# A change to a kernel

A Trainium2 kernel in Tile for eight cores. Each change is traced through the code before it is run; then its result is given, and at the end why.

## The inputs

From the reference program:

~~~python
kernel_name = 'mk_prb_d1_jaxref_r4_0041d0'
~~~

The reference program's inputs, by name, type and shape, before any split over the cores:

~~~text
L0_attn_x: bfloat16 [4, 2048, 256]
L0_attn_w_q: bfloat16 [256, 256]
L0_attn_w_k: bfloat16 [256, 256]
L0_attn_w_v: bfloat16 [256, 256]
L0_attn_w_o: bfloat16 [256, 256]
L0_ffn_weight: bfloat16 [256, 256]
L0_ffn_bias: bfloat16 [256]
L0_ffn_delta_w: bfloat16 [256, 8]
L0_ffn_delta_act: bfloat16 [1]
~~~

## The kernel

This version passes the check below.

~~~python
import math
import concourse.bass as bass
import concourse.tile as tile
from concourse import mybir
from concourse.libnrt import (
    TRN2_NUM_CORES_PER_NODE,
    PhysicalAddress,
    get_dma_mask_from_physical,
    logical_to_physical_core_id,
)
F32 = mybir.dt.float32
BF16 = mybir.dt.bfloat16
I16 = mybir.dt.int16
I32 = mybir.dt.int32
ALU = mybir.AluOpType
ACTF = mybir.ActivationFunctionType
AX = mybir.AxisListType
N_CORES = 8
HEADS, HD, D = 16, 16, 256
BANK = "bank"
TWO_ONES = 1.0 + 0x3F80 / 2.0**23
TWO_MINUS_ONES = -1.0 - 0xBF80 / 2.0**23
PAYLOAD = 4 * D
SUM_FLOOR = 3e-31
OWN = 1024
NKT = 16
NHG = 4
LN2 = math.log(2.0)
QSCALE = 0.25 * 128.0 / LN2
EXP_SCALE = LN2 / 128.0
MARGIN = 70.0
SHIFTS = (0, 43, 85)
Y_BIAS = 16045.7606
A_CYCLE = (3, 2)
def plan_groups():
    groups = []
    for b in range(8):
        items = [(kt, h) for kt in range(16) for h in range(4)]
        on_dve = [0] * 4
        for i in range(18):
            n = A_CYCLE[i % 2] + (2 if i == 17 else 1)
            chunk, items = items[:n], items[n:]
            dve = []
            while len(dve) < n - A_CYCLE[i % 2]:
                dve.append(min((it for it in chunk if it not in dve), key=lambda it: on_dve[it[1]]))
                on_dve[dve[-1][1]] += 1
            groups.append([b, [it for it in chunk if it not in dve], dve, i == 17])
        assert not items
    return groups
def input_shard_spec():
    return {"L0_attn_x": (("core_a", "core_b"), None, None)}
def kernel(tc, ins, outs):
    nc = tc.nc
    out = outs[0]
    xf = ins["L0_attn_x"][:, :, :].flatten_outer_dims()
    pid = nc.sync.partition_id()
    cst = tc.alloc_tile_pool(name="cst", bufs=1)
    wrk = tc.alloc_tile_pool(name="wrk", bufs=3)
    pp = tc.alloc_tile_pool(name="pp", bufs=8)
    pd = tc.alloc_tile_pool(name="pd", bufs=5)
    pools = [pd, pp, wrk, cst]
    ps = {"early": tc.alloc_tile_pool(name="ps_early", bufs=6, space=bass.MemoryType.PSUM)}
    def misc_ps(shape, dtype=F32):
        if "early" in ps:
            return ps["early"].tile(shape, dtype, tag="m", name="misc")
        return ps["d"].tile(shape, dtype, tag="d", name="misc")
    x_sb = cst.tile([128, 16, D], BF16, name="x_sb")
    own0 = nc.sync.snap((pid % 2) * OWN)
    oth0 = nc.sync.snap(OWN - (pid % 2) * OWN)
    for g in range(4):
        base = own0 if g < 2 else oth0
        rows = xf[bass.ds(base + (g % 2) * 512, 512), :]
        nc.sync.dma_start(
            out=x_sb[:, g * 4 : g * 4 + 4, :],
            in_=rows.rearrange("(t p) d -> p t d", p=128),
        )
    wraw = {}
    for nm in ("w_k", "w_q", "w_v", "w_o"):
        t = cst.tile([128, 2, D], BF16, name=nm)
        (nc.scalar if nm in ("w_k", "w_q") else nc.sync).dma_start(out=t[:], in_=ins["L0_attn_" + nm][:, :].rearrange("(c p) i -> p c i", p=128))
        wraw[nm] = t
    nc.scalar.preload_act_table_set("natural_log_exp_and_others")
    wf_raw = cst.tile([128, 2, D], BF16, name="wf_raw")
    nc.sync.dma_start(out=wf_raw[:], in_=ins["L0_ffn_weight"][:, :].rearrange("(c p) i -> p c i", p=128))
    dwa = cst.tile([128, 17], BF16, name="dwa")
    nc.sync.dma_start(out=dwa[:, 0:16].rearrange("p (c b) -> p c b", c=2),
                      in_=ins["L0_ffn_delta_w"][:, :].rearrange("(c p) i -> p c i", p=128))
    nc.sync.dma_start(out=dwa[:, 16:17],
                      in_=ins["L0_ffn_delta_act"][:].rearrange("(a i) -> a i", a=1).to_broadcast([128, 1]))
    bias_sb = cst.tile([1, D], BF16, name="bias_sb")
    nc.sync.dma_start(out=bias_sb[:], in_=ins["L0_ffn_bias"][:].rearrange("(a i) -> a i", a=1))
    ones_f = cst.tile([128, 128], F32, name="ones_f")
    nc.vector.memset(ones_f[:], 1.0)
    id_f = cst.tile([128, 128], F32, name="id_f")
    ident = cst.tile([128, 128], BF16, name="ident")
    for dst in (ident, id_f):
        nc.gpsimd.affine_select(out=dst[:], in_=ones_f[:], compare_op=ALU.is_equal, fill=0.0, base=0,
                                pattern=[[-1, 128]], channel_multiplier=1)
    eps_t = cst.tile([128, 1], F32, name="eps_t")
    nc.vector.memset(eps_t[:], 1e-5)
    tiny_t = cst.tile([128, 1], F32, name="tiny_t")
    nc.vector.memset(tiny_t[:], 1e-18)
    ones512 = cst.tile([1, 128], BF16, name="ones512")
    zeros = cst.tile([128, 32], BF16, name="zeros")
    v_sb = cst.tile([128, NKT, HEADS, 32], BF16, name="v_sb")
    qts = [cst.tile([128, OWN], BF16, name=f"qt{h}") for h in range(NHG)]
    kts = [cst.tile([128, 2 * OWN], BF16, name=f"kt{h}") for h in range(NHG)]
    head_sum = cst.tile([128, 8], BF16, name="head_sum")
    head_f = cst.tile([128, 8], F32, name="head_f")
    head_rows = cst.tile([128, 2, 16], BF16, name="head_rows")
    nc.vector.memset(head_rows[:], 0.0)
    for hg in range(NHG):
        (nc.vector if hg < 2 else nc.gpsimd).memset(kts[hg][:].bitcast(F32), TWO_MINUS_ONES)
        nc.gpsimd.memset(qts[hg][:].bitcast(F32), 0.0)
    nc.gpsimd.memset(ones512[:], 1.0)
    nc.gpsimd.memset(zeros[:], 0.0)
    v_words = v_sb[:].rearrange("p k h d -> p (k h d)").bitcast(F32).rearrange("p (k d) -> p k d", d=16)
    nc.gpsimd.memset(v_words[:, :, 8:16], TWO_ONES)
    mv = cst.tile([128, 16, 2], F32, name="mv")
    rstd = cst.tile([128, 16], F32, name="rstd")
    nbias = cst.tile([128, 16], F32, name="nbias")
    xt = cst.tile([128, 2, 2048], BF16, name="xt")
    def bn(g):
        sts = []
        for t in range(4 * g, 4 * g + 4):
            sts.append(wrk.tile([128, 6], F32, tag="bn", name="st", bufs=8))
            nc.vector.bn_stats(sts[-1][:], x_sb[:, t, :])
        for t in range(4):
            nc.vector.bn_aggr(mv[:, 4 * g + t, :], sts[t][:])
    xns = {}
    def rstds(g):
        sl = slice(4 * g, 4 * g + 4)
        lnv = wrk.tile([128, 4], F32, tag="lnv", name="lnv")
        nc.scalar.activation(lnv[:], mv[:, sl, 1], ACTF.Ln, bias=eps_t[:])
        nc.scalar.activation(rstd[:, sl], lnv[:], ACTF.Exp, scale=-0.5)
    def normalize(g):
        sl = slice(4 * g, 4 * g + 4)
        nc.vector.scalar_tensor_tensor(nbias[:, sl], mv[:, sl, 0], -1.0, rstd[:, sl], op0=ALU.mult, op1=ALU.mult)
        xns[g] = wrk.tile([128, 4, D], BF16, tag="xn", name="xn_bf", bufs=2)
        for t in range(4 * g, 4 * g + 4):
            eng = nc.vector if t % 4 < 3 else nc.gpsimd
            eng.tensor_scalar(xns[g][:, t - 4 * g, :], x_sb[:, t, :], rstd[:, t : t + 1], nbias[:, t : t + 1],
                              op0=ALU.mult, op1=ALU.add)
    own_rstd = cst.tile([128, 8], F32, name="own_rstd")
    own_nbias = cst.tile([128, 8], F32, name="own_nbias")
    warm_ps = ps["early"].tile([128, 512], F32, tag="warm", name="warm_ps", bufs=1)
    def warm(n):
        for _ in range(n):
            nc.tensor.matmul(warm_ps[:], lhsT=qts[0][:, 0:128], rhs=qts[0][:, 512:1024], start=True, stop=True)
    def put_heads():
        nc.vector.tensor_reduce(head_f[:], id_f[:].rearrange("p (h d) -> p h d", h=8), axis=AX.X, op=ALU.add)
        nc.vector.tensor_copy(head_sum[:], head_f[:])
        for half in range(2):
            nc.vector.tensor_copy(head_rows[:, half, 8 * half : 8 * half + 8], head_f[:])
    def transpose_x(g):
        tp = misc_ps([128, 2, 512], BF16)
        for i in range(4):
            for fc in range(2):
                nc.tensor.transpose(tp[:, fc, i * 128 : (i + 1) * 128],
                                    xns[g][:, i, fc * 128 : (fc + 1) * 128], ident[:])
        nc.scalar.copy(xt[:, :, g * 512 : (g + 1) * 512], tp[:])
    def transpose_w(src):
        tp = misc_ps([128, 2, D], BF16)
        for fc in range(2):
            for c in range(2):
                nc.tensor.transpose(tp[:, fc, c * 128 : (c + 1) * 128], src[:, c, fc * 128 : (fc + 1) * 128], ident[:])
        return tp
    def simple_t(nm):
        t = cst.tile([128, 2, D], BF16, name=nm + "t")
        nc.scalar.copy(t[:], transpose_w(wraw[nm])[:])
        return t
    ktc = cst.tile([128, 2, 2 * OWN], BF16, name="ktc")
    qtc = cst.tile([128, 2, OWN], BF16, name="qtc")
    k2 = ps["early"].tile([128, 16, HEADS], F32, tag="k2", name="k2", bufs=1)
    def proj(w, dst, half, m, scale, eng="act"):
        pt = misc_ps([128, 512])
        sl = slice(m * 512, (m + 1) * 512)
        for fc in range(2):
            nc.tensor.matmul(pt[:], lhsT=w[:, fc, half * 128 : (half + 1) * 128], rhs=xt[:, fc, sl], start=fc == 0,
                             stop=fc == 1)
        if eng == "act":
            nc.scalar.mul(dst[:, half, sl], pt[:], scale)
        else:
            nc.vector.tensor_scalar_mul(dst[:, half, sl], pt[:], scale)
    def squares(src, half, m, eng):
        sq = wrk.tile([128, 512], BF16, tag="sq", name="sq", bufs=4)
        part_of = src[:, half, m * 512 : (m + 1) * 512]
        eng.tensor_mul(sq[:], part_of, part_of)
        return sq
    def norms_k(m, eng):
        sqs = [squares(ktc, half, m, eng) for half in range(2)]
        yield
        for half in range(2):
            for t in range(4):
                nc.tensor.matmul(k2[:, 4 * m + t, 8 * half : 8 * half + 8], lhsT=sqs[half][:, t * 128 : (t + 1) * 128],
                                 rhs=head_sum[:], start=True, stop=True)
        yield
    q_len = cst.tile([16, OWN], F32, name="q_len")
    def norms_q(m, eng):
        sqs = [squares(qtc, half, m, eng) for half in range(2)]
        yield
        ps = misc_ps([16, 512])
        for half in range(2):
            nc.tensor.matmul(ps[:], lhsT=head_rows[:, half, :], rhs=sqs[half][:], start=half == 0, stop=half == 1)
        yield
        row = q_len[:, m * 512 : (m + 1) * 512]
        nc.scalar.activation(row, ps[:], ACTF.Ln, bias=tiny_t[0:16])
        nc.scalar.activation(row, row, ACTF.Exp, scale=0.5)
        yield
    def spread(dst, src, hg, cols):
        for h in range(4):
            lo = 64 * (hg % 2) + 16 * h
            nc.sync.dma_start(out=dst[hg][32 * h : 32 * h + 16, cols], in_=src[lo : lo + 16, hg // 2, cols])
    srow = cst.tile([16, OWN], BF16, name="srow")
    k_len = cst.tile([16, 1], F32, name="k_len")
    def k_longest():
        kmx = cst.tile([128, HEADS], F32, name="kmx")
        nc.vector.tensor_reduce(kmx[:], k2[:].rearrange("p t h -> p h t"), axis=AX.X, op=ALU.max)
        tp = misc_ps([16, 128])
        nc.tensor.transpose(tp[:], kmx[:], id_f[:])
        yield
        nc.vector.tensor_reduce(k_len[:], tp[:], axis=AX.X, op=ALU.max)
        nc.scalar.activation(k_len[:], k_len[:], ACTF.Ln, bias=tiny_t[0:16])
        nc.scalar.activation(k_len[:], k_len[:], ACTF.Exp, scale=0.5)
        yield
    def put_shifts(qb):
        sl = slice(qb * 512, (qb + 1) * 512)
        for hg in range(NHG):
            nc.sync.dma_start(out=qts[hg][16:128:32, sl], in_=srow[4 * hg : 4 * hg + 4, sl])
    def shifts(qb):
        sl = slice(qb * 512, (qb + 1) * 512)
        nc.vector.tensor_scalar(srow[:, sl], q_len[:, sl], k_len[:], -4.0 * MARGIN * QSCALE, op0=ALU.mult, op1=ALU.add)
        put_shifts(qb)
    def proj_v(k2, eng):
        pt = misc_ps([128, 2, D])
        for i in range(2):
            kt = 2 * k2 + i
            for fc in range(2):
                nc.tensor.matmul(pt[:, i, :], lhsT=xt[:, fc, kt * 128 : (kt + 1) * 128], rhs=wvt[:, fc, :],
                                 start=fc == 0, stop=fc == 1)
        src = pt[:].rearrange("p k (h d) -> p (k h) d", h=HEADS)
        dst = v_sb[:, 2 * k2 : 2 * k2 + 2, :, 0:16].rearrange("p k h d -> p (k h) d")
        if eng == "act":
            nc.scalar.copy(dst, src)
        else:
            nc.vector.tensor_copy(dst, src)
    groups = plan_groups()
    d_items = sorted({it for g in groups for it in g[2]})
    v_x = cst.tile([128, len(d_items), 2, NHG, 32], BF16, name="v_x")
    def scaled_v(n):
        kt, h = d_items[n]
        for z in range(2):
            nc.gpsimd.tensor_scalar(v_x[:, n, z, :, :], v_sb[:, kt, h:HEADS:4, :],
                                    2.0 ** (-SHIFTS[z + 1] / 128.0), 0.0, op0=ALU.mult, op1=ALU.add)
    every = cst.tile([128, N_CORES, PAYLOAD], BF16, name="every")
    scaled = every[:].rearrange("p r c -> p (r c)").bitcast(F32)
    wft = cst.tile([128, 2, D], BF16, name="wft")
    xq_t = cst.tile([128, 2, OWN], BF16, name="xq_t")
    fac = cst.tile([128, 17], F32, name="fac")
    amax = cst.tile([128, 5, 16], F32, name="amax")
    sc = cst.tile([128, 5, 16], F32, name="sc")
    inv = cst.tile([128, 5, 16], F32, name="inv")
    n_u = 2 * D
    def factors():
        a = cst.tile([128, 17], F32, name="fac_t")
        nc.vector.tensor_scalar(a[:], dwa[:], 8.0, -8.0, op0=ALU.min, op1=ALU.max)
        nc.scalar.activation(a[:], a[:], ACTF.Exp, scale=8.0)
        yield
        nc.vector.tensor_scalar_add(a[:], a[:], 1.0)
        nc.vector.reciprocal(a[:], a[:])
        nc.vector.tensor_scalar(a[:], a[:], -LN2, 0.5 * LN2, op0=ALU.mult, op1=ALU.add)
        nc.scalar.activation(fac[:], a[:], ACTF.Exp)
        yield
    def unit(u):
        return scaled[:, u * n_u : (u + 1) * n_u]
    def blocks3(ap):
        return ap.rearrange("p (b k) -> p b k", k=32)
    wf3 = wf_raw[:].rearrange("p c (b k) -> p (c b) k", k=32)
    def ffn_scales():
        nc.vector.tensor_reduce(amax[:, 4, :], wf3, axis=AX.X, op=ALU.max, apply_absolute_value=True)
        for u in range(4):
            for i in range(2):
                t = 2 * u + i
                nc.gpsimd.tensor_scalar(unit(u)[:, i * D : (i + 1) * D], x_sb[:, t, :], own_rstd[:, t : t + 1],
                                        own_nbias[:, t : t + 1], op0=ALU.mult, op1=ALU.add)
            yield 3
            nc.vector.tensor_reduce(amax[:, u, :], blocks3(unit(u)), axis=AX.X, op=ALU.max, apply_absolute_value=True)
            yield
        nc.vector.tensor_scalar_max(amax[:], amax[:], 1e-30)
        yield
        nc.vector.tensor_single_scalar(amax[:].bitcast(I32), amax[:].bitcast(I32), 0x7F800000, op=ALU.bitwise_and)
        yield
        nc.vector.tensor_scalar_mul(sc[:], amax[:], 0.25)
        yield
        nc.vector.tensor_mul(sc[:, 4, :], sc[:, 4, :], fac[:, 0:16])
        yield
        nc.vector.reciprocal(inv[:], sc[:])
        yield
        nc.vector.tensor_scalar(inv[:, 0:4, :], inv[:, 0:4, :], ifac[:], 0.0, op0=ALU.mult, op1=ALU.add)
        yield
        nc.vector.tensor_scalar_mul(sc[:, 4, :], sc[:, 4, :], fac[:, 16:17])
        yield
    def ffn_unit(u):
        xs = unit(u)
        nc.gpsimd.tensor_mul(blocks3(xs), wf3 if u == 4 else blocks3(xs),
                             inv[:, u, :].unsqueeze(2).to_broadcast([128, 16, 32]))
        yield 3
        nc.vector.tensor_scalar(xs, xs, 6.0, -6.0, op0=ALU.min, op1=ALU.max)
        yield
        mg = wrk.tile([128, n_u], I32, tag="mg", name="mg", bufs=2)
        nc.vector.tensor_single_scalar(mg[:], xs.bitcast(I32), 0x7F800000, op=ALU.bitwise_and)
        yield
        nc.vector.tensor_scalar(mg[:].bitcast(F32), mg[:].bitcast(F32), 1.0, 1.5 * 2.0**22, op0=ALU.max, op1=ALU.mult)
        nc.gpsimd.tensor_add(xs, xs, mg[:].bitcast(F32))
        yield 2
        nc.gpsimd.tensor_sub(xs, xs, mg[:].bitcast(F32))
        yield
        xq = wrk.tile([128, 2, D], BF16, tag="xq", name="xq", bufs=2)
        nc.gpsimd.tensor_mul(blocks3(xq[:].rearrange("p c d -> p (c d)")), blocks3(xs),
                             sc[:, u, :].unsqueeze(2).to_broadcast([128, 16, 32]))
        yield 3
        yield BANK
        dst = wft[:] if u == 4 else xq_t[:, :, u * n_u // 2 : (u + 1) * n_u // 2]
        nc.vector.tensor_copy(dst, transpose_w(xq)[:])
        yield
    E = mybir.EngineType
    region = tc.manual_schedule(engines={E.PE, E.Activation, E.DVE})
    region.__enter__()
    pool, dve = nc.gpsimd, nc.vector
    nk = [norms_k(0, pool), norms_k(1, pool), norms_k(2, dve), norms_k(3, dve)]
    nq = [norms_q(0, pool), norms_q(1, dve)]
    bn(0)
    rstds(0)
    bn(1)
    warm(5)
    wkf = simple_t("w_k")
    wqf = simple_t("w_q")
    normalize(0)
    rstds(1)
    bn(2)
    wvt = simple_t("w_v")
    warm(8)
    transpose_x(0)
    normalize(1)
    for half in range(2):
        proj(wkf, ktc, half, 0, 1.0)
    next(nk[0])
    warm(2)
    rstds(2)
    bn(3)
    transpose_x(1)
    proj_v(0, "act")
    normalize(2)
    rstds(3)
    for half in range(2):
        proj(wkf, ktc, half, 1, 1.0)
    next(nk[1])
    transpose_x(2)
    normalize(3)
    for dst, src in ((own_rstd, rstd), (own_nbias, nbias)):
        nc.vector.tensor_copy(dst[:], src[:, 0:8])
    put_heads()
    proj_v(1, "dve")
    transpose_x(3)
    next(nk[0])
    for half in range(2):
        proj(wkf, ktc, half, 2, 1.0, "dve")
    for half in range(2):
        proj(wqf, qtc, half, 0, QSCALE)
    next(nq[0])
    spread(qts, qtc, 0, slice(0, 512))
    next(nk[1])
    for half in range(2):
        proj(wkf, ktc, half, 3, 1.0)
    spread(kts, ktc, 0, slice(0, 2 * OWN))
    next(nk[2])
    proj_v(2, "dve")
    next(nk[2])
    next(nk[3])
    next(nq[0])
    for half in range(2):
        proj(wqf, qtc, half, 1, QSCALE)
    next(nq[0])
    next(nk[3])
    kl = k_longest()
    next(kl)
    proj_v(3, "dve")
    next(kl)
    proj_v(4, "dve")
    shifts(0)
    spread(qts, qtc, 1, slice(0, OWN))
    spread(kts, ktc, 1, slice(0, 2 * OWN))
    next(nq[1])
    proj_v(5, "act")
    next(nq[1])
    fa = factors()
    next(fa)
    proj_v(6, "dve")
    proj_v(7, "act")
    next(nq[1])
    next(fa)
    ifac = cst.tile([128, 1], F32, name="ifac")
    nc.vector.reciprocal(ifac[:], fac[:, 16:17])
    for hg in range(2, NHG):
        spread(qts, qtc, hg, slice(0, OWN))
        spread(kts, ktc, hg, slice(0, 2 * OWN))
    spread(qts, qtc, 0, slice(512, OWN))
    wot = cst.tile([128, 2, D], BF16, name="w_ot")
    for n in range(len(d_items)):
        scaled_v(n)
    ps.pop("early").release()
    ps["a"] = tc.alloc_tile_pool(name="ps_a", bufs=1, space=bass.MemoryType.PSUM)
    ps["d"] = tc.alloc_tile_pool(name="ps_d", bufs=2, space=bass.MemoryType.PSUM)
    ps["o"] = tc.alloc_tile_pool(name="ps_o", bufs=1, space=bass.MemoryType.PSUM)
    pools[:0] = [ps["o"], ps["d"], ps["a"]]
    recips = cst.tile([128, 8, 4, 4], F32, name="recips")
    lsum = cst.tile([128, 8, 4, 4], F32, name="lsum")
    attn = [cst.tile([128, 4, D], BF16, name=f"attn{qb}") for qb in range(2)]
    a_ps, d_ps = {}, {}
    o_tiles = {}
    pv_queue = []
    pv_state = {"blk": 0, "done": 0}
    d_state = {"y": None, "items": []}
    def qk(ps_ap, b, kt, h):
        qb, hg = b // NHG, b % NHG
        r = slice(32 * h, 32 * h + 32)
        nc.tensor.matmul(ps_ap, lhsT=kts[hg][r, kt * 128 : (kt + 1) * 128],
                         rhs=qts[hg][r, qb * 512 : (qb + 1) * 512], start=True, stop=True)
    def emit_qk(g, again=0):
        b, ah, dh, _ = groups[g]
        t = ps["a"].tile([128, A_CYCLE[g % 2], 512], F32, tag=f"a{g % 2}", name="s_a")
        a_ps[g] = t
        for _ in range(1 + again):
            for i, (kt, h) in enumerate(ah):
                qk(t[:, i, :], b, kt, h)
        d_ps[g] = []
        for kt, h in dh:
            d_ps[g].append(ps["d"].tile([128, 512], F32, tag="d", name="s_d"))
            qk(d_ps[g][-1][:], b, kt, h)
    def flush_d(g, b):
        y, its = d_state["y"], d_state["items"]
        if not its:
            return
        hg, n = b % NHG, len(its)
        nc.vector.tensor_single_scalar(y[1][:, 0:n, :], y[0][:, 0:n, :], SHIFTS[1], op=ALU.add)
        nc.gpsimd.tensor_scalar(y[2][:, 0:n, :], y[0][:, 0:n, :], 1.0, float(SHIFTS[2]), op0=ALU.mult, op1=ALU.add)
        for z, lag in enumerate((1, 2, 5 if b < 7 else 3)):
            for k, (kt, h) in enumerate(its):
                v = v_sb[:, kt, 4 * hg + h, :] if z == 0 else v_x[:, d_items.index((kt, h)), z - 1, hg, :]
                pv_queue.append((g + lag, b, h, v, y[z][:, k, :].bitcast(BF16)))
        d_state["items"] = []
    def emit_d(g):
        b, _, dh, last = groups[g]
        for it, t in zip(dh, d_ps.pop(g)):
            if not d_state["items"]:
                d_state["y"] = [pd.tile([128, 2, 512], I16, tag=f"y{z}", name=f"y{z}") for z in range(3)]
            n = len(d_state["items"])
            d_state["items"].append(it)
            nc.vector.tensor_scalar(d_state["y"][0][:, n, :], t[:], Y_BIAS, 0.0, op0=ALU.add, op1=ALU.max)
            if len(d_state["items"]) == 2:
                flush_d(g, b)
        if last:
            flush_d(g, b)
    def emit_exp(g):
        b, ah, _, _ = groups[g]
        hg, n = b % NHG, len(ah)
        pt = pp.tile([128, n, 512], BF16, tag=f"p{A_CYCLE[g % 2]}", name="pt", bufs=4)
        nc.scalar.activation(pt[:], a_ps.pop(g)[:, 0:n, :], ACTF.Exp, scale=EXP_SCALE)
        for i, (kt, h) in enumerate(ah):
            pv_queue.append((g + 1, b, h, v_sb[:, kt, 4 * hg + h, :], pt[:, i, :]))
    def pv_total(b, h):
        return NKT + 2 * sum(it[1] == h for g in groups if g[0] == b for it in g[2])
    def emit_pv(g, limit, pad):
        b = pv_state["blk"]
        if b not in o_tiles:
            o_tiles[b] = [ps["o"].tile([128, 512], F32, tag="o", name="o_acc"), [0] * 4]
        o, done = o_tiles[b]
        ready = [[x for x in pv_queue if x[0] <= g and x[1] == b and x[2] == h] for h in range(4)]
        left = [pv_total(b, h) - done[h] for h in range(4)]
        finishing = all(len(ready[h]) == left[h] for h in range(4))
        n = max(left) if finishing else min(limit, min(len(r) for r in ready))
        if not finishing:
            n = min([n] + [x - 1 for x in left])
        for k in range(n):
            for h in range(4):
                if k >= len(ready[h]):
                    continue
                x = ready[h][k]
                pv_queue.remove(x)
                done[h] += 1
                nc.tensor.matmul(o[32 * h : 32 * h + 32, :], lhsT=x[3], rhs=x[4], start=done[h] == 1,
                                 stop=done[h] == pv_total(b, h))
        if not finishing:
            for k in range(limit - n if pad and min(done) > 0 else 0):
                for h in range(4):
                    nc.tensor.matmul(o[32 * h : 32 * h + 32, :], lhsT=zeros[:], rhs=xt[:, 0, 0:512], start=False, stop=False)
            return False
        pv_state["blk"] = b + 1
        return True
    def norm_copy(b):
        osb = wrk.tile([128, 512], BF16, tag="osb", name="osb", bufs=2)
        nc.vector.tensor_copy(osb[:], o_tiles[b][0][:])
        return osb
    def norm_rest(b, osb):
        qb, hg = b // NHG, b % NHG
        del o_tiles[b]
        nt = misc_ps([128, 4, 4, 17])
        pick = ident[:].rearrange("p (h d) -> p h d", h=4)[:, :, 0:17]
        for c in range(4):
            nc.tensor.matmul(nt[:, c, :, :], lhsT=osb[:, c * 128 : (c + 1) * 128], rhs=pick, start=True, stop=True)
        nc.vector.tensor_scalar_max(lsum[:, b, :, :], nt[:, :, :, 16], 1e-36)
        nc.vector.reciprocal(recips[:, b, :, :], lsum[:, b, :, :])
        nc.vector.tensor_mul(
            attn[qb][:, :, 4 * hg * HD : (4 * hg + 4) * HD].rearrange("p c (a b) -> p c a b", a=4),
            nt[:, :, :, 0:16], recips[:, b, :, :].unsqueeze(3).to_broadcast([128, 4, 4, 16]))
    mine = [cst.tile([128, PAYLOAD], BF16, name=f"mine{qb}") for qb in range(2)]
    low_mine = cst.tile([128, 8], BF16, name="low_mine")
    low_all = cst.tile([128, N_CORES, 8], BF16, name="low_all")
    nc.gpsimd.memset(low_mine[:], 1.0)
    out_v = out[:, :, :].flatten_outer_dims().rearrange("(r q c p) d -> q p r c d", r=N_CORES, q=2, c=4, p=128)
    part = cst.tile([128, 8, D], F32, name="part")
    def ffn_part(t):
        ps = misc_ps([128, D])
        for fc in range(2):
            nc.tensor.matmul(ps[:], lhsT=xq_t[:, fc, t * 128 : (t + 1) * 128], rhs=wft[:, fc, :], start=fc == 0, stop=False)
        nc.tensor.matmul(ps[:], lhsT=ones512[:], rhs=bias_sb[:], start=False, stop=True)
        nc.vector.tensor_add(part[:, t, :], ps[:], x_sb[:, t, :])
    def out_tiles(qb):
        tp = misc_ps([128, 4, 2, 128], BF16)
        for c in range(4):
            for fc in range(2):
                nc.tensor.transpose(tp[:, c, fc, :], attn[qb][:, c, fc * 128 : (fc + 1) * 128], ident[:])
        at = wrk.tile([128, 4, 2, 128], BF16, tag="at", name="at", bufs=2)
        nc.vector.tensor_copy(at[:], tp[:])
        yield 2
        for c2 in range(2):
            yield BANK
            ps = misc_ps([128, 2, D])
            for i in range(2):
                for fc in range(2):
                    nc.tensor.matmul(ps[:, i, :], lhsT=at[:, 2 * c2 + i, fc, :], rhs=wot[:, fc, :], start=fc == 0,
                                     stop=fc == 1)
            nc.vector.tensor_add(rows(qb, c2), ps[:], part[:, 4 * qb + 2 * c2 : 4 * qb + 2 * c2 + 2, :])
            yield 2
    def rows(qb, c2):
        return mine[qb][:, 2 * c2 * D : 2 * (c2 + 1) * D].rearrange("p (c d) -> p c d", c=2)
    def out_start():
        tp = misc_ps([128, 4, 2, 128], BF16)
        for c in range(4):
            nc.tensor.transpose(tp[:, c, 0, :], attn[1][:, c, 0:128], ident[:])
            nc.tensor.transpose(tp[0:64, c, 1, :], attn[1][:, c, 128:192], ident[:])
        at = wrk.tile([128, 4, 2, 128], BF16, tag="at", name="at", bufs=2)
        nc.vector.tensor_copy(at[:, :, 0, :], tp[:, :, 0, :])
        nc.vector.tensor_copy(at[0:64, :, 1, :], tp[0:64, :, 1, :])
        yield 2
        for c2 in range(2):
            yield BANK
            ps = misc_ps([128, 2, D])
            for i in range(2):
                c = 2 * c2 + i
                nc.tensor.matmul(ps[:, i, :], lhsT=at[:, c, 0, :], rhs=wot[:, 0, :], start=True, stop=False)
                nc.tensor.matmul(ps[:, i, :], lhsT=at[0:64, c, 1, :], rhs=wot[0:64, 1, :], start=False, stop=True)
            two = part[:, 4 + 2 * c2 : 6 + 2 * c2, :]
            nc.vector.tensor_add(two, two, ps[:])
            yield 2
    def out_end():
        tp = misc_ps([128, 4, 128], BF16)
        for c in range(4):
            nc.tensor.transpose(tp[:, c, :], attn[1][:, c, 128:256], ident[:])
        at = wrk.tile([128, 4, 128], BF16, tag="at2", name="at2", bufs=1)
        nc.vector.tensor_copy(at[64:128, :, :], tp[64:128, :, :])
        for c2 in range(2):
            ps = misc_ps([128, 2, D])
            for i in range(2):
                nc.tensor.matmul(ps[:, i, :], lhsT=at[64:128, 2 * c2 + i, :], rhs=wot[64:128, 1, :], start=True, stop=True)
            nc.vector.tensor_add(rows(1, c2), ps[:], part[:, 4 + 2 * c2 : 6 + 2 * c2, :])
    def send(qb):
        with tc.collective(replica_groups=[list(range(N_CORES))], shared_outs=[every[:]], sems=2) as cc:
            halves = (slice(0, 2 * D), slice(2 * D, PAYLOAD))
            incs = [cc.remote_dma_broadcast_einops(every[:, :, half], mine[qb][:, half], remote_sem=recv,
                                                   repeat="R p f -> S p R f")
                    for half, recv in zip(halves, cc.sems)]
            for c2 in range(2):
                cc.wait_inc(cc.sems[c2], incs[c2], acquire=[every[:, :, halves[c2]]])
                for c in (2 * c2, 2 * c2 + 1):
                    nc.sync.dma_start(out=out_v[qb][:, :, c, :], in_=every[:, :, c * D : (c + 1) * D])
    def send_to_first():
        halves = (slice(0, 2 * D), slice(2 * D, 4 * D))
        node = TRN2_NUM_CORES_PER_NODE
        routes = []
        for parity in range(2):
            phys = [logical_to_physical_core_id(k, parity) for k in range(node)]
            routes.append({phys[k]: (k % N_CORES, phys[k - k % N_CORES]) for k in range(node)})
        alike = routes[0] == routes[1]
        with tc.collective(replica_groups=[list(range(N_CORES))], shared_outs=[every[:], low_all[:]], sems=3) as cc:
            inc = cc.remote_dma_broadcast_einops(low_all[:], low_mine[:], remote_sem=cc.sems[2], repeat="R p f -> S p R f")
            for arm in tc.SwitchCoreId([mybir.EngineType.Pool, mybir.EngineType.SP], n=node if alike else 4 * node):
                route = routes[arm.node_id_4 & 1]
                rank, first = route[arm.pa.phys]
                if rank > 0:
                    pa = PhysicalAddress.from_phys(first)
                    mask = get_dma_mask_from_physical(arm.pa.phys, first)
                    for half, sem in zip(halves, cc.sems):
                        cc.remote_dma(every[:, rank, half], mine[1][:, half], remote_sem=sem, pid=pa.pnc,
                                      routing_id=arm.pa.rid, dma_engine_mask=mask)
                else:
                    nc.sync.dma_start(out=out_v[1][:, 0, :, :], in_=mine[1][:].rearrange("p (c d) -> p c d", c=4))
                    peers = [ph for ph, (rk, to) in route.items() if to == first and rk > 0]
                    total = sum(get_dma_mask_from_physical(ph, first).bit_count() for ph in peers)
                    for c2 in range(2):
                        cc.wait_inc(cc.sems[c2], total, acquire=[every[:, :, halves[c2]]])
                        for c in (2 * c2, 2 * c2 + 1):
                            nc.sync.dma_start(out=out_v[1][:, 1:, c, :], in_=every[:, 1:, c * D : (c + 1) * D])
            cc.wait_inc(cc.sems[2], inc, acquire=[low_all[:]])
    norm_done = [False]
    norm_blocks = [0]
    sent = [False]
    def side_early():
        yield 6
        shifts(1)
        yield BANK, 4
        nc.vector.tensor_copy(wot[:], transpose_w(wraw["w_o"])[:])
        yield
    def side_ffn():
        yield 4
        yield from ffn_scales()
        chains.append([side_units(0, 2, 4), None, 0])
        yield from side_units(1, 3)
        while len(chains) > 1:
            yield
        for t in range(8):
            yield BANK
            ffn_part(t)
            yield 2
        while not norm_done[0]:
            yield
        yield BANK
        yield from out_tiles(0)
        send(0)
        sent[0] = True
        while norm_blocks[0] < 7:
            yield
        yield BANK
        yield from out_start()
    def side_units(*us):
        for u in us:
            yield from ffn_unit(u)
    chains = [[side_early(), None, 0], [side_ffn(), None, 0]]
    def side_ready(g, bank):
        for c in chains:
            if g >= c[2] and (bank or c[1] != BANK):
                return c
        return None
    def side_step(g, bank):
        for i, c in enumerate(chains):
            if g >= c[2] and (bank or c[1] != BANK):
                chains.append(chains.pop(i))
                try:
                    c[1] = next(c[0])
                except StopIteration:
                    chains.remove(c)
                    return
                c[2] = g + c[1] if isinstance(c[1], int) else g + 1
                return
    ng = len(groups)
    if True:
        emit_qk(0)
        emit_d(0)
        finished = None
        for g in range(ng + 8):
            if g < ng:
                emit_exp(g)
            if g + 1 < ng:
                emit_qk(g + 1, 1 if g < 4 or (finished is not None and finished[2] == g - 1) else 0)
                emit_d(g + 1)
            bank = g + 1 >= ng or len(groups[g + 1][2]) < 2
            if finished is not None and finished[2] < g - 1 and bank:
                norm_rest(*finished[:2])
                norm_blocks[0] += 1
                norm_done[0] = norm_blocks[0] >= NHG
                finished = None
                bank = False
            side = side_ready(g, bank)
            if pv_state["blk"] < 2 * NHG and emit_pv(g, 2, side is None or side[1] != BANK):
                blk = pv_state["blk"] - 1
                finished = (blk, norm_copy(blk), g)
            if g < ng:
                side_step(g, bank)
        assert not pv_queue and finished is None and sent[0]
        for _ in chains[0][0] if chains else ():
            pass
        nc.vector.tensor_reduce(low_mine[:, 0:1], lsum[:].rearrange("p b c h -> p (b c h)"), axis=AX.X, op=ALU.min)
        out_end()
    region.__exit__(None, None, None)
    send_to_first()
    low = wrk.tile([128, 1], F32, tag="low", name="low")
    nc.vector.tensor_reduce(low[:], low_all[:, :, 0], axis=AX.X, op=ALU.min)
    low_t = misc_ps([1, 128])
    nc.tensor.transpose(low_t[:], low[:], id_f[:])
    low1 = wrk.tile([1, 1], F32, tag="low1", name="low1")
    nc.vector.tensor_reduce(low1[:], low_t[:], axis=AX.X, op=ALU.min)
    redo = cst.tile([1, 1], I32, name="redo")
    nc.vector.tensor_single_scalar(redo[:], low1[:], SUM_FLOOR, op=ALU.is_lt)
    redo_v = nc.values_load(redo[0:1, 0:1], min_val=0, max_val=1)
    def again():
        mx = cst.tile([128, 8, HEADS, 2], F32, name="mx")
        for c in range(8):
            for head in range(HEADS):
                hg, h = head // 4, head % 4
                r = slice(32 * h, 32 * h + 32)
                for i, n in enumerate((3, 1)):
                    t = ps["a"].tile([128, A_CYCLE[i], 512], F32, tag=f"a{i}", name="s_m")
                    for k in range(n):
                        ks = slice((3 * i + k) * 512, (3 * i + k + 1) * 512)
                        nc.tensor.matmul(t[:, k, :], lhsT=qts[hg][r, c * 128 : (c + 1) * 128], rhs=kts[hg][r, ks],
                                         start=True, stop=True)
                    nc.vector.tensor_reduce(mx[:, c, head, i : i + 1], t[:, 0:n, :], axis=AX.XY, op=ALU.max)
        mx1 = cst.tile([128, 8, HEADS], F32, name="mx1")
        nc.vector.tensor_max(mx1[:], mx[:, :, :, 0], mx[:, :, :, 1])
        for qb in range(2):
            tp = misc_ps([16, 512])
            for t in range(4):
                nc.tensor.transpose(tp[:, t * 128 : (t + 1) * 128], mx1[:, 4 * qb + t, :], id_f[:])
            sl = slice(qb * 512, (qb + 1) * 512)
            nc.vector.tensor_add(srow[:, sl], srow[:, sl], tp[:])
            put_shifts(qb)
        for b in range(2 * NHG):
            qb, hg = b // NHG, b % NHG
            o_tiles[b] = [ps["o"].tile([128, 512], F32, tag="o", name="o_acc"), None]
            for kt in range(NKT):
                for i, heads in enumerate(((0, 1), (2, 3))):
                    t = ps["a"].tile([128, A_CYCLE[i], 512], F32, tag=f"a{i}", name="s_a")
                    for k, h in enumerate(heads):
                        qk(t[:, k, :], b, kt, h)
                    pt = pp.tile([128, A_CYCLE[i], 512], BF16, tag=f"p{A_CYCLE[i]}", name="pt", bufs=4)
                    nc.scalar.activation(pt[:, 0:2, :], t[:, 0:2, :], ACTF.Exp, scale=EXP_SCALE)
                    for k, h in enumerate(heads):
                        nc.tensor.matmul(o_tiles[b][0][32 * h : 32 * h + 32, :], lhsT=v_sb[:, kt, 4 * hg + h, :],
                                         rhs=pt[:, k, :], start=kt == 0, stop=kt == NKT - 1)
            norm_rest(b, norm_copy(b))
        for qb in range(2):
            if qb == 1:
                for t in range(4, 8):
                    ffn_part(t)
            for _ in out_tiles(qb):
                pass
            send(qb)
    with tc.If(redo_v != 0):
        again()
    for pl in pools:
        pl.release()
~~~

## The check

Each version is built for the chip and then run in the instruction-level simulator with its race detector on. The run must end, and the outputs must be finite and agree with the reference within bounds. A version can fail by a data race, a semaphore race, a deadlock, NaN or inf, wrong values, a read of memory that it has not written, or a refusal by the build. The simulator fills memory that was never written with NaN and refuses most reads of bytes that still belong to an earlier tile. Tile gives a tile its slot at its first write; tiles of one tag take their slots in the order in which the code first writes them, while other ready work may be reordered; a deadlock over slots is found when the kernel is built.

## Change 1, to the kernel above

~~~diff
--- before.py
+++ after.py
@@ -138,7 +138,7 @@
         nc.vector.scalar_tensor_tensor(nbias[:, sl], mv[:, sl, 0], -1.0, rstd[:, sl], op0=ALU.mult, op1=ALU.mult)
         xns[g] = wrk.tile([128, 4, D], BF16, tag="xn", name="xn_bf", bufs=2)
         for t in range(4 * g, 4 * g + 4):
-            eng = nc.vector if t % 4 < 3 else nc.gpsimd
+            eng = nc.gpsimd if t in (3, 7) else nc.vector
             eng.tensor_scalar(xns[g][:, t - 4 * g, :], x_sb[:, t, :], rstd[:, t : t + 1], nbias[:, t : t + 1],
                               op0=ALU.mult, op1=ALU.add)
     own_rstd = cst.tile([128, 8], F32, name="own_rstd")
@@ -182,13 +182,13 @@
             nc.scalar.mul(dst[:, half, sl], pt[:], scale)
         else:
             nc.vector.tensor_scalar_mul(dst[:, half, sl], pt[:], scale)
-    def squares(src, half, m, eng):
+    def squares(src, half, m):
         sq = wrk.tile([128, 512], BF16, tag="sq", name="sq", bufs=4)
         part_of = src[:, half, m * 512 : (m + 1) * 512]
-        eng.tensor_mul(sq[:], part_of, part_of)
+        nc.vector.tensor_mul(sq[:], part_of, part_of)
         return sq
-    def norms_k(m, eng):
-        sqs = [squares(ktc, half, m, eng) for half in range(2)]
+    def norms_k(m):
+        sqs = [squares(ktc, half, m) for half in range(2)]
         yield
         for half in range(2):
             for t in range(4):
@@ -196,8 +196,8 @@
                                  rhs=head_sum[:], start=True, stop=True)
         yield
     q_len = cst.tile([16, OWN], F32, name="q_len")
-    def norms_q(m, eng):
-        sqs = [squares(qtc, half, m, eng) for half in range(2)]
+    def norms_q(m):
+        sqs = [squares(qtc, half, m) for half in range(2)]
         yield
         ps = misc_ps([16, 512])
         for half in range(2):
@@ -326,9 +326,8 @@
     E = mybir.EngineType
     region = tc.manual_schedule(engines={E.PE, E.Activation, E.DVE})
     region.__enter__()
-    pool, dve = nc.gpsimd, nc.vector
-    nk = [norms_k(0, pool), norms_k(1, pool), norms_k(2, dve), norms_k(3, dve)]
-    nq = [norms_q(0, pool), norms_q(1, dve)]
+    nk = [norms_k(m) for m in range(4)]
+    nq = [norms_q(m) for m in range(2)]
     bn(0)
     rstds(0)
     bn(1)
@@ -338,65 +337,64 @@
     normalize(0)
     rstds(1)
     bn(2)
+    warm(10)
     wvt = simple_t("w_v")
-    warm(8)
     transpose_x(0)
     normalize(1)
+    rstds(2)
     for half in range(2):
         proj(wkf, ktc, half, 0, 1.0)
-    next(nk[0])
-    warm(2)
-    rstds(2)
+    proj_v(0, "act")
     bn(3)
     transpose_x(1)
-    proj_v(0, "act")
     normalize(2)
     rstds(3)
     for half in range(2):
         proj(wkf, ktc, half, 1, 1.0)
-    next(nk[1])
     transpose_x(2)
     normalize(3)
     for dst, src in ((own_rstd, rstd), (own_nbias, nbias)):
         nc.vector.tensor_copy(dst[:], src[:, 0:8])
     put_heads()
-    proj_v(1, "dve")
+    next(nk[0])
     transpose_x(3)
     next(nk[0])
     for half in range(2):
         proj(wkf, ktc, half, 2, 1.0, "dve")
     for half in range(2):
         proj(wqf, qtc, half, 0, QSCALE)
-    next(nq[0])
+    next(nk[1])
     spread(qts, qtc, 0, slice(0, 512))
-    next(nk[1])
     for half in range(2):
         proj(wkf, ktc, half, 3, 1.0)
+    next(nk[1])
     spread(kts, ktc, 0, slice(0, 2 * OWN))
     next(nk[2])
-    proj_v(2, "dve")
+    next(nq[0])
     next(nk[2])
+    next(nq[0])
     next(nk[3])
-    next(nq[0])
-    for half in range(2):
-        proj(wqf, qtc, half, 1, QSCALE)
-    next(nq[0])
     next(nk[3])
     kl = k_longest()
     next(kl)
-    proj_v(3, "dve")
+    proj_v(1, "dve")
+    next(nq[0])
     next(kl)
-    proj_v(4, "dve")
+    proj_v(2, "dve")
     shifts(0)
     spread(qts, qtc, 1, slice(0, OWN))
     spread(kts, ktc, 1, slice(0, 2 * OWN))
+    for half in range(2):
+        proj(wqf, qtc, half, 1, QSCALE)
+    proj_v(3, "act")
+    proj_v(4, "dve")
     next(nq[1])
     proj_v(5, "act")
     next(nq[1])
+    proj_v(6, "dve")
+    proj_v(7, "act")
     fa = factors()
     next(fa)
-    proj_v(6, "dve")
-    proj_v(7, "act")
     next(nq[1])
     next(fa)
     ifac = cst.tile([128, 1], F32, name="ifac")
~~~

### Trace

1. Hunks in order.
 - `normalize`: tiles 11 and 15 of `xns` move from gpsimd to vector; tiles 3 and 7 stay on gpsimd.
 - `squares`, `norms_k`, `norms_q`: the engine argument goes. All squares run on vector into tag `sq` (bufs=4).
 - `nk`/`nq` construction: generators are made without engines; the names `pool` and `dve` vanish.
 - Prologue: `warm(8)` and `warm(2)` become one `warm(10)` before `simple_t("w_v")`; `rstds(2)` and `proj_v(0, "act")` move; the `next` calls on `nk` and `nq` move. `proj_v(1)` to `proj_v(4)` move later, with 3 now on "act". The pair `proj(wqf, qtc, half, 1, QSCALE)` moves below the spreads of head group 1. `factors` starts after `proj_v(7)`. Tags touched include `m` (6 PSUM slots), `sq`, `xn`; buffers include `qtc`, `ktc`, `k2`, `q_len`, `srow`, `qts`, `kts`.

2. `normalize`: are the new operands legal? `tensor_scalar` on vector takes SBUF `x_sb[:, t, :]` and [128,1] scalars from `rstd` and `nbias`, just as t = 0, 1, 2 do. `rstds(g)` and the `nbias` write come before each call: `rstds(2)` comes before `normalize(2)`, and `rstds(3)` is traced after `normalize(2)` and before `normalize(3)`. `bn(2)` is traced before `rstds(2)`, and `bn(3)` before `rstds(3)`. Closed.

3. Are `pool` and `dve` still used anywhere? The later printed code says `nc.gpsimd` and `nc.vector`, and the calls `proj(..., "dve")` pass a string. `squares` has callers only in `norms_k` and `norms_q`, both rewritten. No name is left undefined.

4. `nk` generators: each needs two calls, the first after its `ktc` columns are projected and the second after `put_heads()`.
 - `nk[0]`: both calls come after `put_heads()`, and `proj(wkf, ktc, half, 0, 1.0)` is far above.
 - `nk[1]`: the m=1 projection is above `transpose_x(2)`; the calls come after the Q projection and after the m=3 projection.
 - `nk[2]`: the m=2 projection ("dve") is above; `nk[3]`: the m=3 projection is above.
 All four second calls precede `k_longest()`, so `k2[:, 0:16, :]` is complete at the `kmx` reduction. That holds.

5. `sq` slots: in the order `nk[2]` first, `nq[0]` first, `nk[2]` second, `nq[0]` second, `nk[3]` first, four tiles are open at most (two from `nk[2]`, two from `nq[0]`). Their matmuls are issued before the two tiles of `nk[3]` are written. Four slots suffice.

6. `nq[0]`: three calls are needed. The first squares `qtc[:, half, 0:512]`, written by `proj(wqf, qtc, half, 0, QSCALE)` above. The second issues the matmuls with `head_rows`, which `put_heads` filled. The third, after `proj_v(1, "dve")`, writes `q_len[:, 0:512]`. `shifts(0)` follows and reads `q_len[:, 0:512]` and `k_len`, the latter written by the second `next(kl)`. Good order.
 PSUM tag `m`: the [16,512] tile of `nq[0]` stays open across `tp` of `k_longest` and the tile of `proj_v(1)`. That is three tiles against six slots, and none of the between-work needs the held tile to finish. No cycle.

7. `proj_v`: `wvt` is written by `simple_t("w_v")` before `proj_v(0, "act")`. `proj_v(0)` reads `xt` columns 0 to 255, filled by `transpose_x(0)`; `proj_v(7)` reads 1792 to 2047, filled by `transpose_x(3)`. All eight calls remain, before `scaled_v`. `warm(10)` reads `qts[0]` after its memset and writes only `warm_ps`, which nothing reads.

8. Now the moved Q projection. Question: are all readers of `qtc` columns 512 to 1023 still behind their writer? The writers are:
 `for half in range(2): proj(wqf, qtc, half, 1, QSCALE)`
 With m=1, `sl = slice(512, 1024)`, so `nc.scalar.mul(dst[:, half, sl], pt[:], scale)` writes `qtc[:, 0, 512:1024]` and `qtc[:, 1, 512:1024]`. `qtc` is a `cst` tile with no memset in the printed code; m=0 writes columns 0 to 511 only.
 Readers in the new order:
 - `spread(qts, qtc, 0, slice(0, 512))`: columns 0 to 511, written.
 - `shifts(0)`: does not read `qtc`.
 - `spread(qts, qtc, 1, slice(0, OWN))`: columns 0 to 1023, with OWN = 1024.
 - only then the m=1 projection.

9. Trace that spread. For hg=1: h=0 gives lo = 64; `hg // 2` = 0. The DMA reads `src[64:80, 0, 0:1024]` into `qts[1][0:16, 0:1024]`. For h=1 lo = 80, for h=2 lo = 96, for h=3 lo = 112. Each of the four DMAs takes columns 512 to 1023 of half 0 on partitions 64 to 127. None has a writer at that point in the code.

10. Could Tile put the projection first? Dependencies are tracked from accesses in code order, so the later `scalar.mul` is a write after the DMA's read: it must follow the DMA. The sync queue is outside the manual region, but reordering cannot turn this write-after-read into a read-after-write. The DMA therefore reads bytes never written, on every schedule.

11. Does anything repair it? `spread(qts, qtc, hg, slice(0, OWN))` later runs for hg 2 and 3 only, and `spread(qts, qtc, 0, slice(512, OWN))` repairs only group 0. `qts[1][..., 512:1024]` gets no second data copy; `put_shifts(1)` writes rows 16, 48, 80, 112 only. Block b=5 (qb=1, hg=1) would use these rows in `qk`, so NaN would reach its scores and attention if the run went on.

12. The remaining places. `nq[1]` makes its three calls after the moved projection, so `q_len[:, 512:1024]` is ready for `shifts(1)`. `fa` makes two calls before `ifac` reads `fac[:, 16:17]`. The K spread of group 1 follows all four K projections. These close.

13. Weighing: one fault, certain on every schedule: the four DMAs of `spread(qts, qtc, 1, slice(0, OWN))` read the never-written second half of `qtc`. Later NaN in block 5 is its consequence, met after the read itself. The forecast is a failure as a read of unwritten memory, with NaN the alternative label if the simulator lets the copy pass.

Verdict before the run: it reads memory that it has not written, or goes out of bounds (chance of passing: 2 in 100).

### Result

The version read memory that it had not written, or went out of bounds.

~~~text
concourse.bass_interp.WorkerFailure: Worker process crashed during simulation: 1 (exit code 1), 2 (exit code 1), 3 (exit code 1), 4 (exit code 1), 5 (exit code 1), 6 (exit code 1), 7 (exit code 1), 8 (exit code 1)
Worker 1 raised RuntimeError: Attempt to read data for sbuf tensor qtc_176 (id: 40) accessed memory that's partially uninitialized
(The other workers' errors are in this exception's `raised`, and on stderr.)
~~~

## Trying a fix

Steps 8 to 10 found it: the message's partially uninitialized qtc_176 is `qtc`, whose columns 512 to 1023 `spread(qts, qtc, 1, slice(0, OWN))` reads before the m=1 projection. Splitting that copy keeps the projection where the change put it.

~~~diff
--- before.py
+++ after.py
@@ -383,5 +383,5 @@
     proj_v(2, "dve")
     shifts(0)
-    spread(qts, qtc, 1, slice(0, OWN))
+    spread(qts, qtc, 1, slice(0, 512))
     spread(kts, ktc, 1, slice(0, 2 * OWN))
     for half in range(2):
@@ -403,5 +403,6 @@
         spread(qts, qtc, hg, slice(0, OWN))
         spread(kts, ktc, hg, slice(0, 2 * OWN))
-    spread(qts, qtc, 0, slice(512, OWN))
+    for hg in range(2):
+        spread(qts, qtc, hg, slice(512, OWN))
     wot = cst.tile([128, 2, D], BF16, name="w_ot")
     for n in range(len(d_items)):
~~~

The early copy now reads only columns 0 to 511, written by the m=0 projection. Columns 512 to 1023 of group 1 are copied after the m=1 projection and before the attention blocks, to rows apart from those of `put_shifts`. Each group gets every column once. No tile or slot is added; four more DMAs are issued. The remaining risk is a second fault among the other moved lines, and the slot orders for `m`, `sq` and `xn` show none. Chance of passing: 93 in 100.

The patched version passed the check.

The run confirms that narrowing the early copy and copying the upper half later cures the fault; the patched version was not run on a chip. It adds no needless wait and keeps every move of the change. It gives up only the single full-width copy for group 1: its upper half now comes after the copies of groups 2 and 3. By the code, the later copy could also stand directly after the m=1 projection (not run). The two hunks were tested together.

## Why change 1 failed

The rule is that bytes must be written before they are read; it comes from the check, and Tile takes the order of a read and a write from the code. In the passing kernel the second Q projection stood before `kl = k_longest()`, above the full-width spread. A chip would be harmed too, by the code: `qts[1]` would take whatever bytes the buffer held, and block 5 reads them in `qk` (not run).

The trace in hindsight. The forecast before the failing run was right, by the right cause. Steps 8 and 9 decided it: the writer's columns were set against the spread's columns and order, and step 10 closed the reordering escape. Recounted, the four `lo` values, `hg // 2` = 0 and block 5 (qb=1, hg=1) hold. The result settles the doubt in step 13: the simulator stops at the read and does not let the copy pass on to NaN. The patched version leaves the other moves of change 1 in place and passed, which supports steps 2 to 7 and 12 in the simulator.

To carry over. When a write is moved later, list every reader of its destination with its column range, and check that each reader still comes after the writes of all the columns that it reads.
